# A change to a kernel

A Trainium2 kernel in raw Bass. Each change is traced through the code before it is run; then its result is given, and at the end why.

## The inputs

From the reference program:

~~~python
kernel_name = 'mk_gnn_preln_d4_gnn_r32_41b06c'
~~~

The reference program's inputs, by name, type and shape:

~~~text
x: float32 [3125, 96]
src: int32 [103125]
dst: int32 [103125]
edge_attr_64: float32 [103125, 64]
edge_weight: float32 [103125]
L1_gnn_W_e: float32 [256, 96]
L1_gnn_b_e: float32 [96]
L1_gnn_W_n: float32 [256, 96]
L1_gnn_b_n: float32 [96]
L2_gnn_W1: float32 [96, 96]
L2_gnn_b1: float32 [96]
L2_gnn_W2: float32 [96, 96]
L2_gnn_b2: float32 [96]
L2_gnn_gn1_w: float32 [96]
L2_gnn_gn1_b: float32 [96]
L2_gnn_gn1_a: float32 [96]
L2_gnn_gn2_w: float32 [96]
L2_gnn_gn2_b: float32 [96]
L2_gnn_gn2_a: float32 [96]
L3_gnn_W1: float32 [96, 96]
L3_gnn_b1: float32 [96]
L3_gnn_W2: float32 [96, 96]
L3_gnn_b2: float32 [96]
~~~

## The kernel

This version passes the check below. Parts that the changes do not touch are left out, as marked.

~~~python
from contextlib import ExitStack
import concourse.bass as bass
from concourse import mybir
F32, F16, BF16 = mybir.dt.float32, mybir.dt.float16, mybir.dt.bfloat16
I32, I16 = mybir.dt.int32, mybir.dt.int16
ALU = mybir.AluOpType
ACT = mybir.ActivationFunctionType
AX = mybir.AxisListType
P = 128
N, D, E, DE = 3125, 96, 103125, 64
NT = -(-N // P)
NP = NT * P
LAST = N - (NT - 1) * P
ET = 896
EG = ET // P
WIN = 8
NW = NP // WIN
WPT = P // WIN
WC = WIN * NT
CH = 4
FEW = CH - 1
GW = 4
NG = NW // GW
GT = 2 * (GW - 1) + CH
FRONT = 2 * (GW - 1)
SE = 6
NS = 135
TS = NS * SE
QW = 32
NO_NODE = 4000
H0 = 450
TCLAMP = -(-E // P)
ETC = TCLAMP + 16
ETB = TCLAMP + CH
ETK = FRONT + TCLAMP + GT + 2
NOCOL = -1.0
K_STEPS, ALPHA, BETA = 10, 0.1, 0.9
THETA = BETA ** K_STEPS + ALPHA * sum(BETA ** i for i in range(K_STEPS))
LN_EPS = 1e-5
USCALE = 64.0
RING = 5
EVAC0 = 7
TG = ((0, 7), (7, 13), (13, 19), (19, 25))
LOSCALE = 2048.0
class Scope:
    def __init__(self, nc, ctx, stage):
        self.nc, self.ctx, self.stage = nc, ctx, stage
    def sb(self, name, shape, dt):
        return self.ctx.enter_context(self.nc.sbuf_tensor(f"{self.stage}_{name}", shape, dt))
    def ps(self, name, shape, dt=F32):
        return self.ctx.enter_context(self.nc.psum_tensor(f"{self.stage}_{name}", shape, dt))
    def sem(self, name):
        return self.ctx.enter_context(self.nc.semaphore(f"{self.stage}_{name}"))
class Chain:
    def __init__(self, eng, sem):
        self.eng, self.sem, self.n = eng, sem, 0
    def __call__(self, ins):
        self.n += 1
        ins.then_inc(self.sem, 1)
        self.eng.wait_ge(self.sem, self.n)
def edge_ranges(nc, src_cols, dst_cols, dst_rows, w_cols, tab_d, tabs_d, base_d, row_d, pair_d, key, smod, weight, CT):
    with ExitStack() as ctx:
# ... lines 63 to 107 left out
        HALVES = (slice(0, H0), slice(H0, ET))
# ... lines 109 to 142 left out
        def _(act):
            def twice(a, column):
                nc.scalar.activation(pair[:, a, :, :], column.unsqueeze(2).to_broadcast([P, ETK, 2]), ACT.Copy).then_inc(s_part, 1)
            act.wait_ge(s_in[3], 16)
            twice(1, weight[:, :])
            act.wait_ge(s_rest, 1)
            twice(2, rest[:, 0, :])
            act.wait_ge(s_rest, 2)
            twice(3, rest[:, 1, :])
            act.wait_ge(s_smod, 1)
            twice(0, smod[:, :])
        @block.tensor
        def _(pe):
            for b in range(2):
                pe.wait_ge(s_diag, b + 1)
                flat = spread[:, b, :, :].rearrange("p c e -> p (c e)")
                for h, cols in enumerate(HALVES):
                    pe.matmul(bc[:, 2 * b + h, 0:cols.stop - cols.start], ones[:, :], flat[:, cols],
                              start=True, stop=True).then_inc(s_bc, 1)
        @block.vector
        def _(dve):
# ... lines 164 to 169 left out
            nc.vector.tensor_tensor(spread[:, 0, :, :], ident[:, :].unsqueeze(1).to_broadcast([P, EG, P]),
                                    least[:, :].unsqueeze(2).to_broadcast([P, EG, P]), ALU.mult).then_inc(s_diag, 1)
            do(nc.vector.tensor_reduce(most[:, :], rowsI[:, :, :], AX.X, ALU.max))
            nc.vector.tensor_tensor(spread[:, 1, :, :], ident[:, :].unsqueeze(1).to_broadcast([P, EG, P]),
                                    most[:, :].unsqueeze(2).to_broadcast([P, EG, P]), ALU.mult).then_inc(s_diag, 1)
            do(nc.vector.tensor_copy(rows16[:, :, :], rowsI[:, :, :]))
            dve.sem_inc(s_r16, 1)
# ... lines 177 to 223 left out
def build_matrices(nc, tab_d, pair_d, key, smod, weight, CT, indeg, C_d, W_d):
    NCOL = 3
    HALF = WC // 2
    with ExitStack() as ctx:
# ... lines 228 to 236 left out
        M = m.sb("M", [P, 2, CH, HALF, 2], BF16)
        S = m.sb("S", [P, 2, 4, GT, P // 2, 2], BF16)
# ... lines 239 to 266 left out
        def group_range(eng, regs, g):
            eng.load(regs, tab[0:1, bass.ds(g, 1), :])
            why = "edge_ranges clamps the tables"
            first = nc.s_assert_within(eng.snap(regs[0]), 0, FRONT + TCLAMP, skip_runtime_bounds_check_because=why)
            ends = [nc.s_assert_within(eng.snap(regs[1 + i]), 1, FRONT + TCLAMP + 1,
                                       skip_runtime_bounds_check_because=why) for i in range(GW)]
            return first, ends
        def group_over(eng, reg, g):
            eng.load([reg], tab[0:1, bass.ds(g, 1), GW + 1:GW + 2])
            return nc.s_assert_within(eng.snap(reg), 0, 2, skip_runtime_bounds_check_because="two flags")
        @block.gpsimd
        def _(pool):
# ... lines 279 to 290 left out
            def columns(b, g):
# ... lines 292 to 300 left out
                for odd in range(2):
                    pairs = kw[:, b, :, :, :].rearrange("p (i o) c z -> p i o c z", o=2)[:, :, odd, :, :]
                    at = bases[:, b, :].rearrange("p (i o) -> p i o", o=2)[:, :, odd]
                    nc.gpsimd.tensor_tensor(
                        pairs,
                        key[:, bass.ds(t + 2 * odd, 2 * CH)].rearrange("p (i c) -> p i c", c=CH).unsqueeze(3).to_broadcast([P, 2, CH, 2]),
                        at.unsqueeze(2).unsqueeze(3).to_broadcast([P, 2, CH, 2]), ALU.subtract).then_inc(s_cols, 1)
                pool.wait_ge(s_cols, n + 3)
                pool.sem_inc(s_taken, 1)
# ... lines 310 to 317 left out
            def columns(b, g):
                sp.load([reg], tab[0:1, bass.ds(g, 1), 0:1])
                t = nc.s_assert_within(sp.snap(reg), 0, FRONT + TCLAMP,
                                       skip_runtime_bounds_check_because="edge_ranges clamps the tables")
                sp.dma_start(sw[:, b, :, :, :].rearrange("p a t z -> p a (t z)"),
                             pair_d[:, :, bass.ds(t * 2, 2 * GT)]).then_inc(s_sw, 16)
# ... lines 324 to 351 left out
        def _(dve):
# ... lines 353 to 361 left out
            TILE = [P, GT, P // 2, 2]
            def sources(b, g):
                dve.wait_ge(s_sw, g * 16 + 16)
                nc.vector.tensor_tensor(S[:, bass.ds(b, 1), 0, :, :, :].rearrange("p o t a z -> p (o t) a z"),
                                        colsS[:, :, :].unsqueeze(1).to_broadcast(TILE),
                                        sw[:, bass.ds(b, 1), 0, :, :].rearrange("p o t z -> p (o t) z").unsqueeze(2).to_broadcast(TILE),
                                        ALU.is_equal).then_inc(s_hot, 1)
            def weighted(b, part, g):
                if part == 0:
                    dve.wait_ge(s_hot, g + 1)
                nc.vector.tensor_tensor(S[:, bass.ds(b, 1), 1 + part, :, :, :].rearrange("p o t a z -> p (o t) a z"),
                                        S[:, bass.ds(b, 1), 0, :, :, :].rearrange("p o t a z -> p (o t) a z"),
                                        sw[:, bass.ds(b, 1), 1 + part, :, :].rearrange("p o t z -> p (o t) z").unsqueeze(2).to_broadcast(TILE),
                                        ALU.mult)
            def targets(b, i, w, past):
                def onehots(first, end):
                    shape = [P, end - first, HALF, 2]
                    return nc.vector.tensor_tensor(
                        M[:, i % 2, first:end, :, :], colsM[:, :, :].unsqueeze(1).to_broadcast(shape),
                        kw[:, bass.ds(b, 1), i, first:end, :].rearrange("p o c z -> p (o c) z").unsqueeze(2).to_broadcast(shape),
                        ALU.is_equal)
                dve.wait_ge(s_built, w + 1)
                dve.sem_inc(s_taken, 1)
                with dve.If(past > 0):
                    onehots(FEW, CH)
                onehots(0, FEW).then_inc(s_made, 1)
            def one_more(b, i, t):
# ... lines 389 to 406 left out
                nc.vector.tensor_tensor(Sx[:, 1:4, :], Sx[:, 0, :].unsqueeze(1).to_broadcast([P, 3, P]),
                                        wx[:, :].unsqueeze(2).to_broadcast([P, 3, P]), ALU.mult).then_inc(s_xmade, 1)
            def group(b, g):
                past = group_over(dve, over, g)
# ... lines 411 to 447 left out
            def products(b, i, tiles):
                for u in tiles:
                    for part in range(4):
                        out = win[:, i, 0:WC] if part == 0 else win[:, i, WC:2 * WC]
                        mm = pe.matmul(out, S[:, b, part, 2 * i + u, :, :].rearrange("p a z -> p (a z)"),
                                       M[:, i % 2, u, :, :].rearrange("p a z -> p (a z)"),
                                       start=(u == 0 and part == 0), stop=(u == FEW - 1 and part in (0, 3)),
                                       skip_group_check=True)
                return mm
            def more_products(i):
                for part in range(4):
                    out = win[:, i, 0:WC] if part == 0 else win[:, i, WC:2 * WC]
                    mm = pe.matmul(out, Sx[:, part, :], Mx[:, :], start=False, stop=False, skip_group_check=True)
                return mm
            def turn(j, b):
                pe.wait_ge(s_ct, j * len(TG) + len(TG))
                pe.wait_ge(s_evac, j * (2 * WPT) + 2 * WPT + EVAC0 - 1)
                for g, (first, end) in enumerate(TG):
                    for k in range(first, end):
                        mm = pe.transpose(tp[:, g, k - first, :], Cblk[:, b, k, :], ident[:, :])
                    mm.then_inc(s_tp, 1)
# ... lines 469 to 497 left out
            def turned(j, g):
                first, end = TG[g]
                act.wait_ge(s_tp, j * len(TG) + g + 1)
                nc.scalar.activation(CT[:, bass.ds(j, 1), first * P:end * P],
                                     tp[:, g, 0:end - first, :].rearrange("p k d -> p (k d)").unsqueeze(1), ACT.Copy,
                                     accum_out=indeg[:, bass.ds(j * len(TG) + g, 1)]).then_inc(s_ct, 1)
            def node_tile(j, b, before):
                act.wait_ge(s_cst[b], (j - b) * 8 + 1)
                for u in range(WPT):
                    act.wait_ge(s_built, j * WPT + u + 3)
                    nc.scalar.activation(Cblk[:, b, :, u * WIN:(u + 1) * WIN],
                                         win[:, u % 4, 0:WC].rearrange("p (d k) -> p k d", d=WIN),
                                         ACT.Copy, scale=0.5).then_inc(s_evac, 1)
                    act.wait_ge(s_wst[u % 4], j * 64 + u // 4 * 16 + 1)
                    nc.scalar.activation(Wwin[:, u % 4, :], win[:, u % 4, WC:2 * WC], ACT.Copy).then_inc(s_evac, 1)
                    if before and u in (3, 5, 7, 9):
                        turned(j - 1, (u - 3) // 2)
# ... lines 515 to 521 left out
def layernorm_relu(nc, do, act_do, x, out, stat, scratch, eps=LN_EPS):
    mean, var, rstd = stat[:, 0, :], stat[:, 1, :], stat[:, 2, :]
    do(nc.vector.tensor_reduce(mean, x, AX.X, ALU.add))
    do(nc.vector.tensor_scalar(mean, mean, 1.0 / D, None, ALU.mult))
    do(nc.vector.tensor_tensor(out, x, mean.unsqueeze(2).to_broadcast([P, NT, D]), ALU.subtract))
    do(nc.vector.tensor_tensor(scratch, out, out, ALU.mult))
    do(nc.vector.tensor_reduce(var, scratch, AX.X, ALU.add))
    do(nc.vector.tensor_scalar(var, var, 1.0 / D, eps, ALU.mult, ALU.add))
    act_do()
    do(nc.vector.reciprocal(rstd, rstd))
    do(nc.vector.scalar_tensor_tensor(out, out, 0.0, rstd.unsqueeze(2).to_broadcast([P, NT, D]), ALU.max, ALU.mult))
def propagate(nc, x_in, CT, indeg, x_out_d):
    with ExitStack() as ctx:
# ... lines 535 to 538 left out
        U = m.sb("U", [P, 2, NT, 2, D], F16)
# ... lines 540 to 547 left out
        acc = m.ps("acc", [P, RING, 512])
# ... lines 549 to 556 left out
        s_acc = m.sem("products_done")
# ... lines 558 to 566 left out
        def _(sp):
            sp.dma_start(x[:, :, :], x_in.rearrange("(k p) f -> p k f", p=P)).then_inc(s_x, 16)
            sp.wait_ge(s_fin, NT)
            sp.dma_start(x_out_d.rearrange("(k p) f -> p k f", p=P), x[:, :, :]).then_inc(s_st, 16)
            sp.wait_ge(s_st, 16)
        @block.vector
        def _(dve):
            do = Chain(dve, s_v)
            def root(n):
                def wait():
                    dve.sem_inc(s_var, 1)
                    dve.wait_ge(s_root, n)
                return wait
# ... lines 580 to 599 left out
            def step(nxt, at, n):
                for k in range(NT):
                    dve.wait_ge(s_lo, n + k + 1 + RING)
                    nc.vector.tensor_tensor(s[:, k % RING, :], lo[:, k % RING, :], acc[:, k % RING, 0:D], ALU.add).then_inc(s_s, 1)
                    dve.wait_ge(s_s, n + k + 1 + RING)
                    if nxt is None:
                        nc.vector.scalar_tensor_tensor(x[:, k, :], s[:, k % RING, :], c[:, k:k + 1], x[:, k, :],
                                                       ALU.mult, ALU.add).then_inc(s_fin, 1)
                        continue
                    nc.vector.scalar_tensor_tensor(v[:, k % RING, :], s[:, k % RING, :], a[:, k:k + 1], g[:, k, :],
                                                   ALU.mult, ALU.add).then_inc(s_new, 1)
                    dve.wait_ge(s_hi, n + k + 1)
                    nc.vector.tensor_tensor(d[:, k % RING, :], v[:, k % RING, :], U[:, nxt, k, 0, :], ALU.subtract).then_inc(s_d, 1)
# ... lines 613 to 618 left out
        def _(act):
# ... lines 620 to 624 left out
            def step(nxt, n):
                for k in range(NT + 1):
                    if k < NT:
                        act.wait_ge(s_acc, n + k + 1)
                        nc.scalar.activation(lo[:, k % RING, :], acc[:, k % RING, D:2 * D], ACT.Copy,
                                             scale=1.0 / LOSCALE).then_inc(s_lo, 1)
                        if nxt is not None:
                            act.wait_ge(s_new, n + k + 1)
                            nc.scalar.activation(U[:, nxt, k, 0, :], v[:, k % RING, :], ACT.Copy).then_inc(s_hi, 1)
                    if k >= 1 and nxt is not None:
                        act.wait_ge(s_d, n + k)
                        nc.scalar.activation(U[:, nxt, k - 1, 1, :], d[:, (k - 1) % RING, :], ACT.Copy,
                                             scale=LOSCALE).then_inc(s_u, 1)
# ... lines 638 to 643 left out
        def _(pe):
# ... lines 645 to 652 left out
            def step(cur, n):
                for k in range(NT):
                    pe.wait_ge(s_lo, n + k + 1)
                    pe.wait_ge(s_s, n + k + 1)
                    for t in range(NT):
                        if k == 0:
                            pe.wait_ge(s_u, n + t + 1)
                        mm = pe.matmul(acc[:, k % RING, 0:2 * D], CT[:, t, k * P:(k + 1) * P],
                                       U[:, cur, t, :, :].rearrange("p a f -> p (a f)"),
                                       start=(t == 0), stop=(t == NT - 1))
                    mm.then_inc(s_acc, 1)
            for i in range(0, K_STEPS - 2, 2):
                for b in range(2):
# ... lines 666 to 668 left out
class EdgeStart:
    def __init__(self, aggT, dstF, dstI, ew, tab, base, slots, strides, offs, near, Wa, ident, srcs, hot, z, y, G):
        self.aggT, self.dstF, self.dstI, self.ew, self.tab, self.base = aggT, dstF, dstI, ew, tab, base
        self.slots, self.strides, self.offs, self.near = slots, strides, offs, near
        self.Wa, self.ident, self.srcs = Wa, ident, srcs
        self.hot, self.z, self.y, self.G = hot, z, y, G
def node_terms(nc, x_in, src_cols, dst_cols, w_cols, We, be, Wn, bn, tabs_d, base_d, P_d, Q3_d, x, start):
    D2 = 2 * D
    with ExitStack() as ctx:
# ... lines 678 to 684 left out
        W = m.sb("W", [D, 2, D2], F32)
# ... lines 686 to 689 left out
        Q3 = m.sb("Q3", [P, NT, 3, D2], BF16)
        tp = m.ps("tp", [P, 2, 512])
        prod = m.ps("prod", [P, 4, 512])
        s_x = m.sem("x_loaded")
        s_w = m.sem("weights_loaded")
# ... lines 695 to 712 left out
        def _(sp):
# ... lines 714 to 726 left out
            for q in range(5):
                t = slice(5 * q, 5 * q + 5)
                sp.wait_ge(s_P, 5 * q + 5)
                sp.dma_start(P_d.rearrange("(k p) f -> p k f", p=P)[:, t, :], Pn[:, t, :]).then_inc(s_st, 16)
# ... lines 731 to 736 left out
        def _(pool):
# ... lines 738 to 740 left out
            nc.gpsimd.iota(thirdI[:, :], pattern=[[0, 1]], base=0, channel_multiplier=43).then_inc(s_c, 1)
            nc.gpsimd.iota(start.slots[:, :], pattern=[[1, QW]], base=0, channel_multiplier=0, **small)
            nc.gpsimd.iota(start.strides[:, :], pattern=[[QW, NP // QW + 1]], base=0, channel_multiplier=0, **small)
            nc.gpsimd.memset(start.hot[:, :, :, :], 0.0)
            nc.gpsimd.memset(start.aggT[:, :], 0.0)
            nc.gpsimd.memset(start.z[:, :, :, :], 0.0)
# ... lines 747 to 752 left out
            nc.gpsimd.tensor_tensor(start.near[:, :].rearrange("p (s u) -> p s u", u=SE),
                                    start.dstF[:, :].rearrange("p (s u) -> p s u", u=SE),
                                    start.base[:, :].unsqueeze(2).to_broadcast([P, NS, SE]), ALU.subtract)
        @block.vector
        def _(dve):
            do = Chain(dve, s_v)
            def root():
                dve.sem_inc(s_var, 1)
                dve.wait_ge(s_root, 1)
# ... lines 762 to 772 left out
            for k in range(NT):
                dve.wait_ge(s_P, k + 1)
                nc.vector.tensor_tensor(Qf[:, k, :], prod[:, k % 4, D2:2 * D2], bias[:, :], ALU.add).then_inc(s_Q, 1)
                if k % 5 == 4:
                    dve.wait_ge(s_Q, k + 1)
                    q = slice(k - 4, k + 1)
                    do(nc.vector.tensor_copy(Q3[:, q, 0, :], Qf[:, q, :]))
                    do(nc.vector.tensor_tensor(Qf[:, q, :], Qf[:, q, :], Q3[:, q, 0, :], ALU.subtract))
# ... lines 781 to 784 left out
        def _(act):
            act.wait_ge(s_var, 1)
            nc.scalar.sqrt(stat[:, 2, :], stat[:, 1, :]).then_inc(s_root, 1)
            for k in range(NT + 1):
                if k < NT:
                    act.wait_ge(s_tp, k + 1)
                    nc.scalar.activation(hT[:, k % 2, :], tp[0:D, k % 2, 0:P], ACT.Copy).then_inc(s_hT, 1)
                if k >= 1:
                    act.wait_ge(s_pr, k)
                    nc.scalar.activation(Pn[:, k - 1, :], prod[:, (k - 1) % 4, 0:D2], ACT.Copy).then_inc(s_P, 1)
# ... lines 795 to 810 left out
def gated_edges(nc, x_in, src_cols, dst_cols, w_cols, attr, We, be, Wn, bn, tabs_d, base_d, row_d, P_d, Q3_d, x, wdeg):
    D2 = 2 * D
    QR = 3 * QW
    DG = D + 2
    with ExitStack() as ctx:
# ... lines 816 to 824 left out
        offs = m.sb("offs", [P, NS], F32)
        slots = m.sb("slots", [P, QW], F32)
        strides = m.sb("strides", [P, NP // QW + 1], F32)
        ident = m.sb("ident", [P, P], F32)
        Wa = m.sb("Wa", [DE, D2], F32)
        count = m.sb("count", [P, NT], F32)
        at = m.sb("at", [DE, 2, SE * P], F32)
        rows = m.sb("rows", [QR, 2, SE * P], I16)
        Qs = m.sb("Qs", [QR, 2, D2], BF16)
        Qx = m.sb("Qx", [QR, D2], BF16)
        R = m.sb("R", [P, 2, SE, D2], F32)
        hot = m.sb("hot", [P, 2, SE, QW], F32)
        hotx = m.sb("hotx", [P, SE, QW], F32)
        nearx = m.sb("nearx", [P, SE], F32)
        hotT = m.sb("hotT", [QR, 2, SE, P], BF16)
        hotTx = m.sb("hotTx", [QR, SE, P], BF16)
        offx = m.sb("offx", [QR, 1], F32)
        z = m.sb("z", [P, 2, SE, D2], F32)
        y = m.sb("y", [P, 2, SE, D2], F32)
        G = m.sb("G", [P, 2, SE, DG], F32)
        start = EdgeStart(aggT, dstF, dstI, ew, tab, base, slots, strides, offs, near, Wa, ident, srcs, hot, z, y, G)
        node_terms(nc, x_in, src_cols, dst_cols, w_cols, We, be, Wn, bn, tabs_d, base_d, P_d, Q3_d, x, start)
        zp = [m.ps(f"zp{h}", [P, SE, 256]) for h in range(2)]
        turn = [zp[h][:, :, :].rearrange("p (b u) f -> p b (u f)", u=2) for h in range(2)]
        acc = [m.ps(f"acc{h}", [P, 512]) for h in range(2)]
        s_at = [m.sem(f"attributes_loaded{h}") for h in range(2)]
        s_rows = [m.sem(f"target_rows_loaded{h}") for h in range(2)]
        s_Qs = [m.sem(f"target_terms_loaded{h}") for h in range(2)]
        s_R = [m.sem(f"source_terms_gathered{h}") for h in range(2)]
        s_taken = m.sem("waits_taken")
        s_hot = m.sem("onehots_made")
        s_hT = m.sem("turned_onehots_made")
        s_att = m.sem("attribute_products_done")
        s_z = m.sem("z_summed")
        s_add = m.sem("z_out")
        s_abs = m.sem("magnitudes_made")
        s_e = m.sem("exponentials_made")
        s_l = m.sem("logarithms_made")
        s_ms = m.sem("gate_log_and_message_made")
        s_g = m.sem("gates_made")
        s_G = m.sem("gated_messages_made")
        s_seg = m.sem("step_aggregated")
        s_acc = m.sem("sums_accumulated")
        s_xoff = m.sem("more_targets_offset")
        s_xT = m.sem("more_turned_onehots_made")
# ... lines 870 to 881 left out
        def step_base(eng, reg):
            return nc.s_assert_within(eng.snap(reg), 0, N - 1, skip_runtime_bounds_check_because=why)
        def step_ranges(eng, reg):
            return nc.s_assert_within(eng.snap(reg), 1, NP // QW, skip_runtime_bounds_check_because=why)
        def two_steps(eng, old, new, s):
            for a, b in zip(old, new):
                eng.reg_mov(a, b)
            if isinstance(s, int) and s == NS - 1:
                eng.load(new[0:2], tab[0:1, s + 2, :])
            else:
                eng.load(new, tab[0:1, bass.ds(s + 2, 2), :])
        def past(b, v):
            return nc.s_assert_within(b + v * QW, 0, N - 1, skip_runtime_bounds_check_because=why)
        @block.sync
        def _(sp):
# ... lines 897 to 926 left out
        def _(pool):
            for s in range(NS):
                h = s % 2
                pool.wait_ge(s_add, s + 1)
                for u in range(SE):
                    nc.gpsimd.indirect_dma_start(
                        R[:, h, u, :], None, P_d,
                        bass.IndirectOffsetOnAxis(ap=srcs[:, s * SE + u:s * SE + u + 1], axis=0)).then_inc(s_R[h], 16)
        @block.vector
        def _(dve):
# ... lines 937 to 944 left out
            def turned(h, s, turn):
                dve.wait_ge(s_rows[h], turn * 16 + 16)
                nc.vector.tensor_scalar(hotT[:, h, :, :].rearrange("p u e -> p (u e)"), rows[:, h, :],
                                        offs[0:QR, bass.ds(s, 1)], None, ALU.is_equal).then_inc(s_hT, 1)
            def more_turned(h, s):
                n = step_ranges(dve, new[2 * h + 1])
                with dve.If(n > 1):
                    with dve.Fori(1, n, 1) as v:
                        dve.wait_ge(s_xz, dve.snap(more_t) + 1)
                        dve.reg_add(more_t, more_t, 1)
                        nc.vector.tensor_tensor(offx[:, :], offs[0:QR, bass.ds(s, 1)], strides[0:QR, bass.ds(v, 1)],
                                                ALU.add).then_inc(s_xoff, 1)
                        dve.wait_ge(s_xoff, dve.snap(more_t))
                        nc.vector.tensor_scalar(hotTx[:, :, :].rearrange("p u e -> p (u e)"), rows[:, h, :],
                                                offx[:, :], None, ALU.is_equal).then_inc(s_xT, 1)
                    dve.wait_ge(s_xz, dve.snap(more_t) + 1)
                    dve.sem_inc(s_taken, 1)
                dve.sem_inc(s_xend, 1)
            def onehots(h, s):
                nc.vector.tensor_copy(G[:, h, :, D:D + 1], ew[:, bass.ds(s * SE, SE)].unsqueeze(2))
                nc.vector.tensor_tensor(hot[:, h, :, :], slots[:, :].unsqueeze(1).to_broadcast([P, SE, QW]),
                                        near[:, bass.ds(s * SE, SE)].unsqueeze(2).to_broadcast([P, SE, QW]),
                                        ALU.is_equal).then_inc(s_hot, 1)
            def add(h, s, turn):
                dve.wait_ge(s_R[h], (turn * 16 + 16) * SE)
                dve.wait_ge(s_z, s + 3)
                nc.vector.tensor_tensor(zp[h][:, :, 0:D2], zp[h][:, :, 0:D2], R[:, h, :, :], ALU.add).then_inc(s_add, 1)
            def logs(h, s):
                dve.wait_ge(s_l, s + 2)
                nc.vector.scalar_tensor_tensor(z[:, h, :, D:], zp[h][:, :, D:D2], 0.0, y[:, h, :, D:],
                                               ALU.max, ALU.add)
                nc.vector.scalar_tensor_tensor(z[:, h, :, 0:D], zp[h][:, :, 0:D], 0.0, y[:, h, :, 0:D],
                                               ALU.min, ALU.subtract).then_inc(s_ms, 1)
            def gated(h, s):
                dve.wait_ge(s_g, s + 3)
                nc.vector.tensor_tensor(G[:, h, :, 0:D], y[:, h, :, 0:D], z[:, h, :, D:],
                                        ALU.mult).then_inc(s_G, 1)
            def accumulate(h, s, regs):
                b = step_base(dve, regs[2 * h])
                n = step_ranges(dve, regs[2 * h + 1])
                dve.wait_ge(s_seg, s + 3)
                dve.wait_ge(s_acc, s + 4)
                into = aggT[:, bass.ds(b, QW)]
                nc.vector.tensor_tensor(into, into, acc[h][0:DG, 0:QW], ALU.add).then_inc(s_acc, 1)
                first = s * SE
                if not isinstance(s, int):
                    first = nc.s_assert_within(first, 0, TS - SE,
                                               skip_runtime_bounds_check_because="one range before the first step")
                with dve.If(n > 1):
                    with dve.Fori(1, n, 1) as v:
                        dve.reg_add(more_a, more_a, 1)
                        nc.vector.tensor_tensor(nearx[:, :], near[:, bass.ds(first, SE)],
                                                strides[:, bass.ds(v, 1)].to_broadcast([P, SE]), ALU.subtract).then_inc(s_xnear, 1)
                        dve.wait_ge(s_xnear, dve.snap(more_a))
                        nc.vector.tensor_tensor(hotx[:, :, :], slots[:, :].unsqueeze(1).to_broadcast([P, SE, QW]),
                                                nearx[:, :].unsqueeze(2).to_broadcast([P, SE, QW]),
                                                ALU.is_equal).then_inc(s_xhot, 1)
                        dve.wait_ge(s_xseg, dve.snap(more_a))
                        more = aggT[:, bass.ds(past(b, v), QW)]
                        nc.vector.tensor_tensor(more, more, acc[h][0:DG, 0:QW], ALU.add).then_inc(s_xacc, 1)
                        dve.wait_ge(s_xacc, dve.snap(more_a))
                        dve.sem_inc(s_taken, 1)
            def step(h, s, turn, last):
                gated(h, s - 2)
                if h == 0:
                    two_steps(dve, old, new, s)
                more_turned(h, s)
                add(h, s, turn)
                if not last:
                    turned(1 - h, s + 1, turn + h)
                logs(1 - h, s - 1)
                accumulate(h, s - 2, old)
                onehots(h, s)
            do(nc.vector.memset(zp[1][:, :, 0:D2], 0.0))
            turned(0, 0, 0)
            with dve.Fori(0, NS // 2) as pair:
                for h in range(2):
                    step(h, pair * 2 + h, pair, False)
            step(0, NS - 1, NS // 2, True)
            gated(1, NS - 2)
            logs(0, NS - 1)
            accumulate(1, NS - 2, old)
            gated(0, NS - 1)
            accumulate(0, NS - 1, new)
            dve.sem_inc(s_whole, 1)
            for q in range(5):
                k = slice(5 * q, 5 * q + 5)
                cnt = count[:, k]
                sums = turn[q // 3][:, q % 3, 0:5 * DG].rearrange("p (k f) -> p k f", f=DG)
                into = z[:, 0, :, :].rearrange("p u f -> p (u f)")[:, 0:5 * D].rearrange("p (k f) -> p k f", f=D)
                dve.wait_ge(s_turn, q + 1)
                do(nc.vector.tensor_copy(wdeg[:, k], sums[:, :, D]))
                do(nc.vector.tensor_scalar(cnt, sums[:, :, D + 1], 1.0, None, ALU.max))
                do(nc.vector.reciprocal(cnt, cnt))
                do(nc.vector.tensor_tensor(into, sums[:, :, 0:D], cnt.unsqueeze(2).to_broadcast([P, 5, D]), ALU.mult))
                do(nc.vector.tensor_tensor(x[:, k, :], x[:, k, :], into, ALU.add))
        @block.scalar
        def _(act):
            act.preload_act_table_set("natural_log_exp_and_others")
            act.sem_inc(s_l, 1)
            act.sem_inc(s_g, 1)
            def gates(h, s):
                act.wait_ge(s_ms, s + 4)
                nc.scalar.activation(y[:, h, :, 0:D], z[:, h, :, 0:D], ACT.Exp).then_inc(s_g, 1)
            def magnitude(h, s):
                act.wait_ge(s_add, s + 3)
                nc.scalar.activation(y[:, h, :, :], zp[h][:, :, 0:D2], ACT.Abs).then_inc(s_abs, 1)
            def softplus(h, s):
                act.wait_ge(s_abs, s + 1)
                nc.scalar.activation(y[:, h, :, :], y[:, h, :, :], ACT.Exp, scale=-1.0).then_inc(s_e, 1)
                act.wait_ge(s_e, s + 1)
                nc.scalar.activation(y[:, h, :, :], y[:, h, :, :], ACT.Ln, bias=1.0).then_inc(s_l, 1)
            def step(h, s):
                magnitude(h, s)
                gates(1 - h, s - 1)
                softplus(h, s)
            with act.Fori(0, NS // 2) as pair:
                for h in range(2):
                    step(h, pair * 2 + h)
            step(0, NS - 1)
            gates(0, NS - 1)
        @block.tensor
        def _(pe):
            pe.sem_inc(s_add, 2)
            pe.sem_inc(s_ms, 2)
            pe.sem_inc(s_att, 2)
            pe.sem_inc(s_z, 2)
            pe.sem_inc(s_hT, 2)
            pe.sem_inc(s_xend, 2)
            pe.sem_inc(s_xz, 1)
            pe.sem_inc(s_acc, 2)
            pe.sem_inc(s_hot, 2)
            old = [pe.alloc_register(f"pe_old{r}") for r in range(4)]
# ... lines 1078 to 1093 left out
                mm.then_inc(s_att, 1)
                with pe.If(n > 1):
                    with pe.Fori(1, n, 1):
                        pe.reg_add(more_q, more_q, 1)
                        pe.wait_ge(s_xT, pe.snap(more_q))
                        pe.wait_ge(s_xQ, pe.snap(more_q) * 16)
                        for u in range(SE):
                            mm = pe.matmul(out[u], hotTx[:, u, :], Qx[:, :], start=False, stop=False,
                                           skip_group_check=True)
                        mm.then_inc(s_xz, 1)
                pe.wait_ge(s_hT, s + 3)
                pe.wait_ge(s_Qs[h], turn * 16 + 16)
                for u in range(SE):
                    mm = pe.matmul(out[u], hotT[:, h, u, :], Qs[:, h, :], start=False, stop=True, skip_group_check=True)
                mm.then_inc(s_z, 1)
            def aggregate(h, s, regs):
                n = step_ranges(pe, regs[2 * h + 1])
                pe.wait_ge(s_hot, s + 3)
                pe.wait_ge(s_acc, s + 3)
                pe.wait_ge(s_G, s + 3)
                for u in range(SE):
                    mm = pe.matmul(acc[h][0:DG, 0:QW], G[:, h, u, :], hot[:, h, u, :], start=(u == 0), stop=(u == SE - 1))
                mm.then_inc(s_seg, 1)
                with pe.If(n > 1):
                    with pe.Fori(1, n, 1):
                        pe.reg_add(more_s, more_s, 1)
                        pe.wait_ge(s_xhot, pe.snap(more_s))
                        for u in range(SE):
                            mm = pe.matmul(acc[h][0:DG, 0:QW], G[:, h, u, :], hotx[:, u, :], start=(u == 0),
                                           stop=(u == SE - 1))
                        mm.then_inc(s_xseg, 1)
            def step(h, s, turn):
                sums(h, s, turn)
                aggregate(h, s - 2, old)
            with pe.Fori(0, NS // 2) as pair:
                for h in range(2):
                    step(h, pair * 2 + h, pair)
            step(0, NS - 1, NS // 2)
            aggregate(1, NS - 2, old)
            aggregate(0, NS - 1, new)
            pe.wait_ge(s_acc, NS + 4)
            pe.wait_ge(s_whole, 1)
            for k in range(NT):
# ... lines 1137 to 1141 left out
def residual_gcn(nc, x, C_d, layers):
    with ExitStack() as ctx:
        m = Scope(nc, ctx, "layer2")
        C = m.sb("C", [P, NT, NT, P], F16)
        h = m.sb("h", [P, NT, D], F32)
        cv = m.sb("cv", [P, NT, D], F32)
        U = m.sb("U", [P, NT, 3, D], BF16)
        ident = m.sb("ident", [P, P], F32)
        mask = m.sb("mask", [P, 2, P], F32)
        W = m.sb("W", [D, 2, D], F32)
# ... lines 1152 to 1158 left out
        sd = m.sb("sd", [P, D], F32)
        tp = m.ps("tp", [P, 4, 512])
        acc = m.ps("acc", [P, 4, 512])
        tot = tp[:, 2:4, :]
        s_par = m.sem("parameters_loaded")
# ... lines 1164 to 1177 left out
        s_u2 = m.sem("third_parts_made")
        s_acc = m.sem("aggregates_done")
        s_p2 = m.sem("third_sums_out")
        s_cv = m.sem("conv_tiles_made")
# ... lines 1182 to 1186 left out
        NL = len(layers)
        @block.sync
        def _(sp):
            for i, (w, b, gw, gb, ga) in enumerate(layers):
                sp.dma_start(W[:, i, :], w).then_inc(s_par, 16)
                for q, vct in enumerate((b, gw, gb, ga)):
                    sp.dma_start(vec[:, i, q, :], vct.rearrange("(o f) -> o f", o=1).to_broadcast([P, D])).then_inc(s_par, 16)
            for j in range(NT):
                sp.dma_start(C[:, j, :, :].rearrange("p k d -> p (k d)"), C_d[j, :, :]).then_inc(s_C[j // 5], 16)
        @block.gpsimd
        def _(pool):
            nc.gpsimd.iota(mask[:, 0, :], pattern=[[1, P]], base=0, channel_multiplier=0,
                           allow_small_or_imprecise_dtypes=True).then_inc(s_c, 1)
            nc.gpsimd.iota(mask[:, 1, :], pattern=[[0, P]], base=0, channel_multiplier=1,
                           allow_small_or_imprecise_dtypes=True).then_inc(s_c, 1)
        @block.vector
        def _(dve):
            do = Chain(dve, s_v)
            def root(n):
                def wait():
                    dve.sem_inc(s_var, 1)
                    dve.wait_ge(s_root, n)
                return wait
# ... lines 1210 to 1215 left out
            for i in range(NL):
# ... lines 1217 to 1229 left out
                for j in range(NT):
                    dve.wait_ge(s_p2, base + j + 1)
                    do(nc.vector.scalar_tensor_tensor(part[:, j % 2, :], acc[:, j % 4, D:2 * D], 2.0,
                                                      part[:, j % 2, :], ALU.mult, ALU.add))
                    do(nc.vector.scalar_tensor_tensor(part[:, j % 2, :], acc[:, j % 4, 0:D], 2.0,
                                                      part[:, j % 2, :], ALU.mult, ALU.add))
                    nc.vector.tensor_tensor(cv[:, j, :], part[:, j % 2, :], vec[:, i, 0, :], ALU.add).then_inc(s_cv, 1)
                dve.wait_ge(s_sum, i + 1)
                do(nc.vector.scalar_tensor_tensor(mu[:, :], tot[:, 0, 0:D], 1.0 / N, vec[:, i, 3, :], ALU.mult, ALU.mult))
                do(nc.vector.tensor_tensor(cv[:, :, :], cv[:, :, :], mu[:, :].unsqueeze(1).to_broadcast([P, NT, D]), ALU.subtract))
                dve.sem_inc(s_xc, 1)
                dve.wait_ge(s_sqs, (i + 1) * 5)
# ... lines 1242 to 1244 left out
                do(nc.vector.tensor_tensor(sd[:, :], sd[:, :], vec[:, i, 1, :], ALU.mult))
                do(nc.vector.tensor_tensor(cv[:, :, :], cv[:, :, :], sd[:, :].unsqueeze(1).to_broadcast([P, NT, D]), ALU.mult))
                do(nc.vector.tensor_tensor(cv[:, :, :], cv[:, :, :], vec[:, i, 2, :].unsqueeze(1).to_broadcast([P, NT, D]), ALU.add))
                do(nc.vector.scalar_tensor_tensor(h[:, :, :], cv[:, :, :], 0.0, h[:, :, :], ALU.max, ALU.add))
            do(nc.vector.tensor_tensor(x[:, :, :], x[:, :, :], h[:, :, :], ALU.add))
        @block.scalar
        def _(act):
            act.wait_ge(s_var, 1)
            nc.scalar.sqrt(stat[:, 2, :], stat[:, 1, :]).then_inc(s_root, 1)
            for i in range(NL):
# ... lines 1255 to 1265 left out
                for j in range(NT):
                    act.wait_ge(s_acc, base + j + 1)
                    if base + j >= 2:
                        act.wait_ge(s_cv, base + j - 1)
                    nc.scalar.activation(part[:, j % 2, :], acc[:, j % 4, 2 * D:3 * D], ACT.Copy,
                                         scale=2.0).then_inc(s_p2, 1)
                act.wait_ge(s_xc, i + 1)
# ... lines 1273 to 1277 left out
        def _(pe):
            pe.wait_ge(s_id, 1)
            pe.wait_ge(s_par, 16 * 5 * NL)
            for i in range(NL):
# ... lines 1282 to 1292 left out
                for j in range(NT + 2):
                    if j < NT:
# ... lines 1295 to 1298 left out
                        for k in range(NT):
                            if j == 0:
                                pe.wait_ge(s_u2, base + k + 1)
                            mm = pe.matmul(acc[:, j % 4, 0:3 * D], C[:, j, k, :],
                                           U[:, k, :, :].rearrange("p a f -> p (a f)"),
                                           start=(k == 0), stop=(k == NT - 1))
                        mm.then_inc(s_acc, 1)
                    if j >= 2:
                        t = j - 2
# ... lines 1308 to 1311 left out
                for q in range(5):
# ... lines 1313 to 1317 left out
                    mm.then_inc(s_sqs, 1)
def stream_plan(orders, slots):
    holder, last, uses, loads = [None] * slots, [None] * slots, [], []
    for u, j in enumerate(j for order in orders for j in order):
        hit = j in holder
        if not hit:
            s = holder.index(None) if None in holder else min(range(slots), key=lambda q: last[q])
            loads.append((j, s, last[s]))
            holder[s] = j
        s = holder.index(j)
        last[s] = u
        uses.append((j, s, not hit))
    return uses, loads
def weighted_gcn(nc, x, W_d, wdeg, layers, out):
    RW = 9
    RT = 3
    KA = 16
    orders = (list(range(NT)), list(range(NT))[::-1])
    uses, loads = stream_plan(orders, RW)
    with ExitStack() as ctx:
# ... lines 1338 to 1341 left out
        V = m.sb("V", [P, NT, D], F32)
        ident = m.sb("ident", [P, P], F32)
        colno = m.sb("colno", [P, P], F32)
        W = m.sb("W", [D, 2, D], F32)
# ... lines 1346 to 1353 left out
        acc = m.ps("acc", [P, 4, 512])
# ... lines 1355 to 1367 left out
        s_acc = m.sem("aggregates_done")
# ... lines 1369 to 1374 left out
        NL = len(layers)
        GROUPS = NT // 5
# ... lines 1377 to 1380 left out
        def group(g):
            return slice(NT - 5 * (g + 1), NT - 5 * g)
# ... lines 1383 to 1398 left out
        def _(pool):
            nc.gpsimd.iota(colno[:, :], pattern=[[1, P]], base=0, channel_multiplier=0,
                           allow_small_or_imprecise_dtypes=True).then_inc(s_c, 1)
            nc.gpsimd.iota(ident[:, :], pattern=[[0, P]], base=0, channel_multiplier=1,
                           allow_small_or_imprecise_dtypes=True).then_inc(s_c, 1)
        @block.vector
        def _(dve):
            do = Chain(dve, s_v)
            def root(n):
                def wait():
                    dve.sem_inc(s_var, 1)
                    dve.wait_ge(s_root, n)
                return wait
# ... lines 1412 to 1424 left out
            def by_source(u):
                j, s, load = uses[u]
                if load:
                    dve.wait_ge(s_W[s], landed[u])
                if u >= RT:
                    dve.wait_ge(s_acc, u - RT + 1)
                nc.vector.tensor_copy(turn[:, u % RT, KA:, :],
                                      ring[:, s, :, KA:].rearrange("p d k -> p k d")).then_inc(s_turn2, 1)
# ... lines 1433 to 1442 left out
            for i in range(NL):
# ... lines 1444 to 1451 left out
                for n, j in enumerate(orders[i]):
                    dve.wait_ge(s_acc, base + n + 1)
                    if n + RT < NT:
                        by_source(base + n + RT)
# ... lines 1456 to 1467 left out
        def _(act):
# ... lines 1469 to 1472 left out
            def by_source(u):
                j, s, load = uses[u]
                if load:
                    act.wait_ge(s_W[s], landed[u])
                if u >= RT:
                    act.wait_ge(s_acc, u - RT + 1)
                nc.scalar.activation(turn[:, u % RT, 0:KA, :], ring[:, s, :, 0:KA].rearrange("p d k -> p k d"),
                                     ACT.Copy).then_inc(s_turn, 1)
            for i in range(NL):
# ... lines 1482 to 1486 left out
                for n in range(RT, NT + RT):
                    if n < NT:
                        by_source(i * NT + n)
                    if i == 1 and (n - RT) % 5 == 4:
                        g = (n - RT) // 5
                        act.wait_ge(s_exp, 2 * g + 1)
                        nc.scalar.activation(ex[:, :, :], h[:, group(g), :], ACT.Exp).then_inc(s_e, 1)
                        act.wait_ge(s_exp, 2 * g + 2)
                        nc.scalar.activation(stat[:, 2, group(g)], stat[:, 1, group(g)], ACT.Ln).then_inc(s_e, 1)
        @block.tensor
        def _(pe):
            pe.wait_ge(s_par, 16 * 2 * NL)
            for i in range(NL):
# ... lines 1500 to 1510 left out
                for n in range(NT):
# ... lines 1512 to 1515 left out
                    for k in range(NT):
                        if n == 0:
                            pe.wait_ge(s_V, base + k + 1)
                        mm = pe.matmul(acc[:, n % 4, 0:D], turn[:, (base + n) % RT, k, :], V[:, k, :],
                                       start=(k == 0), stop=(k == NT - 1))
                    mm.then_inc(s_acc, 1)
def gnn(nc, x, src_cols, dst_cols, dst_rows, attr, w_cols, We, be, Wn, bn, W1, b1, W2, b2,
        g1w, g1b, g1a, g2w, g2b, g2a, V1, c1, V2, c2, out):
    tab_d = nc.dram_tensor("group_table", [P, GW + 2], I16, kind="Internal").ap()
    pair_d = nc.dram_tensor("edge_pairs", [P, 4, 2 * ETK], BF16, kind="Internal").ap()
    tabs_d = nc.dram_tensor("step_table", [1, NS + 2, 2], I16, kind="Internal").ap()
    base_d = nc.dram_tensor("step_bases", [P, NS], F32, kind="Internal").ap()
    Q3_d = nc.dram_tensor("target_terms", [NP, 6 * D], BF16, kind="Internal").ap()
    C_d = nc.dram_tensor("C_blocks", [NT, P, NP], F16, kind="Internal").ap()
    W_d = nc.dram_tensor("W_blocks", [NT, P, NP], F32, kind="Internal").ap()
    row_d = nc.dram_tensor("target_rows", [1, ET * P], I16, kind="Internal").ap()
    P_d = nc.dram_tensor("source_terms", [NP, 2 * D], F32, kind="Internal").ap()
    x1_d = nc.dram_tensor("x_after_layer0", [NP, D], F32, kind="Internal").ap()
    with ExitStack() as outer:
        o = Scope(nc, outer, "graph")
        indeg = o.sb("indeg", [P, NT * len(TG)], F32)
        CT = o.sb("CT", [P, NT, NP], F16)
# ... lines 1538 to 1552 left out
def kernel(x, src, dst, edge_attr_64, edge_weight, L1_gnn_W_e, L1_gnn_b_e, L1_gnn_W_n, L1_gnn_b_n,
# ... lines 1554 to 1558 left out
    def padded(a, n, value=0):
        a = np.asarray(a)
        out = np.full((n,) + a.shape[1:], value, a.dtype)
        out[:len(a)] = a
        return out
    def columns(a):
        return np.ascontiguousarray(a.reshape(ET, P)[:ETC].T)
# ... lines 1566 to 1581 left out
    for name, a in arrays.items():
        a = arrays[name] = np.ascontiguousarray(a)
        args[name] = nc.dram_tensor(f"in_{name}", a.shape, mybir.dt.from_np(a.dtype), kind="ExternalInput").ap()
    out = nc.dram_tensor("out", (NP, D), F32, kind="ExternalOutput").ap()
# ... lines 1586 to 1589 left out
~~~

## The check

Each version is built for the chip and then run in the instruction-level simulator with its race detector on. The run must end, and the outputs must be finite and agree with the reference within bounds. A version can fail by a data race, a semaphore race, a deadlock, NaN or inf, wrong values, a read of memory that it has not written, or a refusal by the build. The simulator fills memory that was never written with NaN and refuses most reads of bytes that still belong to an earlier tile.

## Change 1, to the kernel above

~~~diff
--- before.py
+++ after.py
@@ -847,6 +847,9 @@
         zp = [m.ps(f"zp{h}", [P, SE, 256]) for h in range(2)]
         turn = [zp[h][:, :, :].rearrange("p (b u) f -> p b (u f)", u=2) for h in range(2)]
         acc = [m.ps(f"acc{h}", [P, 512]) for h in range(2)]
+        gate = (acc[0][:, QW:QW + 5 * D].rearrange("p (u f) -> p u f", f=D), acc[1][:, QW:QW + D].unsqueeze(1))
+        slot = acc[1][:, QW + D:2 * QW + D]
+        TILES = (slice(0, 5), slice(5, SE))
         s_at = [m.sem(f"attributes_loaded{h}") for h in range(2)]
         s_rows = [m.sem(f"target_rows_loaded{h}") for h in range(2)]
         s_Qs = [m.sem(f"target_terms_loaded{h}") for h in range(2)]
@@ -962,7 +965,7 @@
                 dve.sem_inc(s_xend, 1)
             def onehots(h, s):
                 nc.vector.tensor_copy(G[:, h, :, D:D + 1], ew[:, bass.ds(s * SE, SE)].unsqueeze(2))
-                nc.vector.tensor_tensor(hot[:, h, :, :], slots[:, :].unsqueeze(1).to_broadcast([P, SE, QW]),
+                nc.vector.tensor_tensor(hot[:, h, :, :], slot.unsqueeze(1).to_broadcast([P, SE, QW]),
                                         near[:, bass.ds(s * SE, SE)].unsqueeze(2).to_broadcast([P, SE, QW]),
                                         ALU.is_equal).then_inc(s_hot, 1)
             def add(h, s, turn):
@@ -977,7 +980,8 @@
                                                ALU.min, ALU.subtract).then_inc(s_ms, 1)
             def gated(h, s):
                 dve.wait_ge(s_g, s + 3)
-                nc.vector.tensor_tensor(G[:, h, :, 0:D], y[:, h, :, 0:D], z[:, h, :, D:],
+                nc.vector.tensor_tensor(G[:, h, TILES[0], 0:D], gate[0], z[:, h, TILES[0], D:], ALU.mult)
+                nc.vector.tensor_tensor(G[:, h, TILES[1], 0:D], gate[1], z[:, h, TILES[1], D:],
                                         ALU.mult).then_inc(s_G, 1)
             def accumulate(h, s, regs):
                 b = step_base(dve, regs[2 * h])
@@ -1009,13 +1013,16 @@
                 if h == 0:
                     two_steps(dve, old, new, s)
                 more_turned(h, s)
+                logs(1 - h, s - 1)
                 add(h, s, turn)
                 if not last:
                     turned(1 - h, s + 1, turn + h)
-                logs(1 - h, s - 1)
                 accumulate(h, s - 2, old)
                 onehots(h, s)
             do(nc.vector.memset(zp[1][:, :, 0:D2], 0.0))
+            do(nc.vector.tensor_copy(slot, slots[:, :]))
+            do(nc.vector.memset(acc[0][:, QW:], 0.0))
+            do(nc.vector.memset(acc[1][:, QW:QW + D], 0.0))
             turned(0, 0, 0)
             with dve.Fori(0, NS // 2) as pair:
                 for h in range(2):
@@ -1045,7 +1052,8 @@
             act.sem_inc(s_g, 1)
             def gates(h, s):
                 act.wait_ge(s_ms, s + 4)
-                nc.scalar.activation(y[:, h, :, 0:D], z[:, h, :, 0:D], ACT.Exp).then_inc(s_g, 1)
+                nc.scalar.activation(gate[0], z[:, h, TILES[0], 0:D], ACT.Exp)
+                nc.scalar.activation(gate[1], z[:, h, TILES[1], 0:D], ACT.Exp).then_inc(s_g, 1)
             def magnitude(h, s):
                 act.wait_ge(s_add, s + 3)
                 nc.scalar.activation(y[:, h, :, :], zp[h][:, :, 0:D2], ACT.Abs).then_inc(s_abs, 1)
@@ -1055,8 +1063,8 @@
                 act.wait_ge(s_e, s + 1)
                 nc.scalar.activation(y[:, h, :, :], y[:, h, :, :], ACT.Ln, bias=1.0).then_inc(s_l, 1)
             def step(h, s):
+                gates(1 - h, s - 1)
                 magnitude(h, s)
-                gates(1 - h, s - 1)
                 softplus(h, s)
             with act.Fori(0, NS // 2) as pair:
                 for h in range(2):
~~~

### Trace

1. The diff, hunk by hunk.
 - Names: `gate[0]` is `acc[0][:, 32:512]` as five tiles of 96. `gate[1]` is `acc[1][:, 32:128]`. `slot` is `acc[1][:, 128:160]`. `TILES` splits SE=6 into 5+1.
 - `onehots`: the VectorE comparison reads `slot` (bank of `acc[1]`) instead of SBUF `slots`.
 - `gated`: two VectorE products read `gate[0]` and `gate[1]` instead of `y[:, h, :, 0:D]`. The second increments `s_G`.
 - DVE `step`: `logs(1 - h, s - 1)` moves ahead of `add` and `turned`.
 - DVE prologue: a copy into `slot` and memsets of `acc[0][:, 32:]` and `acc[1][:, 32:128]`.
 - `gates`: two ScalarE Exp writes, to both `acc` banks. The second increments `s_g`.
 - ACT `step`: `gates(1 - h, s - 1)` moves ahead of `magnitude(h, s)`.

2. Shapes and space. `acc[h]` is 512 fp32, so 2 KiB and one bank. 32 + 5·96 = 512 fits exactly in `acc[0]`. In `acc[1]`, 32+96 = 128 and 128+32 = 160. Each `zp[h]` is 6·256·4 = 6144 bytes, three banks. Six plus two make eight banks, as before, and no allocation is added.

3. Operand legality. `gated` has one PSUM input (`gate`) and one SBUF input (`z`). `onehots` has `slot` in PSUM and `near` in SBUF. The Trainium skill on PSUM allows VectorE one PSUM tensor input, which both satisfy. All PSUM writes by ScalarE and VectorE are fp32. `gate[1]` is [P,1,96], matching `z[:, h, 5:6, D:]`. Nothing here is refused by the rules known.

4. First reads. Step 0 `gated(0, -2)` reads both gates; the prologue memsets `acc[0][:, 32:512]` and `acc[1][:, 32:128]` first, each through `do`, which waits. `slot` is copied before `onehots(0, 0)`. ACT's first `gates(1, -1)` waits `s_ms` >= 3. PE gives 2, and `logs(1, -1)`, after the prologue, gives the third. Initialisation is covered.

5. Does `start=(u == 0)` of the aggregate destroy the gate data? `first_mm` clears only the written bits over the bank, not data. The gates are never matmul targets, and the aggregate's own 32 columns are rewritten by its group. Values survive.

6. Single-buffered gate: can `gates(s-1)` overwrite it before `gated(s-2)` reads it? In DVE step s the order is `gated(s-2)`, `more_turned`, `logs(s-1)`. `gates(s-1)` waits `s_ms` >= s+3, which is exactly the increment of that `logs` (2 from PE, then one each for steps 0..s). VectorE is strict FIFO, and the write follows the read. For s=10 the threshold is 13, and 2+11 = 13. The bytes of the gate are ordered.

7. Deadlock through the moves? `logs(s-1)` waits `s_l` >= s+1, produced by `softplus(s-1)` in ACT step s-1 (1 initial plus s). ACT step s waits `s_ms` from that `logs`, then `magnitude` waits `s_add` from `add(s)`, which waits only `s_R` and `s_z`. In the last step, s=134, `gates(133)` brings `s_g` to 1+135 = 136, and `gated(1, 133)` needs 136. After `logs(0, 134)` `s_ms` is 2+136 = 138, and `gates(0, 134)` needs 138. There is no cycle.

8. PE versus VectorE in the `acc` banks. `aggregate(h, s-2)` waits `s_G` >= s+1, which `gated(s-2)` of DVE step s reaches, so the reads of `gate` precede it. `onehots(s)` reads `slot` after `accumulate(s-2)` has waited `s_seg` >= s+1 and, for extra ranges, `s_xseg`. The next aggregate needs `gated(s-1)` in DVE step s+1, behind `onehots(s)`. This pair is ordered.

9. PE versus ScalarE. The question is what separates `aggregate(h, s-2)` from `gates(1-h, s-1)`. Take s=10, h=0.
 - PE: `aggregate(0, 8)` waits `s_hot` >= 11, `s_acc` >= 11, `s_G` >= 11, then writes `acc[0][0:98, 0:32]`.
 - DVE step 10: `gated(0, 8)` makes `s_G` 11; then `logs(1, 9)` makes `s_ms` 13. Between them there is no wait on `s_seg`.
 - ACT: `gates(1, 9)` waits only `s_ms` >= 13, then writes `acc[0][:, 32:512]` and `acc[1][:, 32:128]`.
 Both the PE matmuls and the ScalarE Exp follow `gated(0, 8)` with nothing between them, in the same bank `acc[0]` and in all four quadrants. Columns are disjoint, but the skill's PSUM page says two engines in one bank and quadrant collide whatever the columns.

10. Could an unprinted wait at the head of `sums` close this? `aggregate` is printed in full. `sums(s)` waiting for `gates(s-1)` is impossible with those unchanged lines: in the passing code `gates(s-1)` needed `logs(s-1)`, which stood after `add(s)`, which waits `s_z` from `sums(s)`. That would have been a cycle. The other direction needs DVE or ACT to wait for the step's aggregate before `gates`. ACT has only `s_ms`, and DVE has only `s_g`, `s_l` and the `more_turned` waits (`s_xz`, `s_xoff`), all unrelated to `s_seg`. The pair remains unordered.

11. ScalarE versus VectorE. After `logs(1, 9)` DVE goes on with `add(0, 10)`, `turned`, `accumulate(0, 8)`, which reads `acc[0][0:98, 0:32]`, and `onehots(0, 10)`, which reads `slot` in `acc[1]`. None waits `s_g` for `gates(1, 9)`; that wait (`s_g` >= 12) comes in `gated(1, 9)` of DVE step 11. So ScalarE's writes to both banks are also unordered with these reads. The long `add` may usually let the Exp finish first, but that is timing, not a wait. `magnitude(10)` follows `gates(9)` but signals `s_abs` only to ACT itself on the printed lines, so it does not protect `accumulate(8)`.

12. The old code kept the gates in SBUF `y`, so ScalarE never entered the `acc` banks and needed no such wait. The Exp target is new in that bank, while the waits were carried over unchanged.

13. Weighing. Shapes, initial contents, semaphore counts and arithmetic all hold, and no hang appears. The fault is the missing order between ScalarE's gate writes and both PE's aggregate and VectorE's `accumulate`/`onehots` in the same banks and quadrants, from the first steps on. An ordering-based detector should report a PSUM bank conflict before any value matters. The remaining doubt is whether disjoint columns with favourable timing escape it.

Verdict before the run: it fails with a data race (chance of passing: 14 in 100).

### Result

The version failed with a data race.

~~~text
PsumBankConflict: PSUM bank conflict (core 0): Activation WRITE(layer1_acc0) and the earlier PE WRITE(layer1_acc0) both use PSUM bank 6, partitions 0-31, and nothing orders them: the earlier instruction is PE instruction #12913 and engine Activation is only synchronized with PE instructions through #12898.
Prior Instruction I-19800 :  PE Matmult out=[dt.float32@layer1_acc0_set:[[512, 98], [1, 32]]] in=[dt.float32@layer1_hot_set+64:[[384, 128], [1, 32]], dt.float32@layer1_G_set+196:[[1176, 128], [1, 98]]] start_tensor_calc=False stop_tensor_calc=False tile_size=(128, 128) tile_position=(0, 0) 
Current Instruction I-19670 : ACT Activation wait:S[layer1_gate_log_and_message_made]>=R[Activation_tmp_19667] out=[dt.float32@layer1_acc0_set+32:[[512, 128], [1, 480]]] in=[dt.float32@layer1_z_set+1152:[[2304, 128], [192, 5], [1, 96]], 0, 1, 0] func=ActivationFunctionType.Exp 
~~~

## Trying a fix

Step 9 found this fault: the message's Activation WRITE(layer1_acc0), waiting only on `layer1_gate_log_and_message_made` (`s_ms`), meets the PE WRITE(layer1_acc0), instruction #12913, in bank 6, with Activation synchronized only through #12898. The repair orders the gate writes behind `accumulate` and `onehots`, tail included.

~~~diff
--- before.py
+++ after.py
@@ -1030,6 +1030,6 @@
             step(0, NS - 1, NS // 2, True)
             gated(1, NS - 2)
+            accumulate(1, NS - 2, old)
             logs(0, NS - 1)
-            accumulate(1, NS - 2, old)
             gated(0, NS - 1)
             accumulate(0, NS - 1, new)
@@ -1064,4 +1064,5 @@
                 nc.scalar.activation(y[:, h, :, :], y[:, h, :, :], ACT.Ln, bias=1.0).then_inc(s_l, 1)
             def step(h, s):
+                act.wait_ge(s_hot, s + 3)
                 gates(1 - h, s - 1)
                 magnitude(h, s)
~~~

Two initial counts plus `onehots` of steps 0 to s make s + 3, so the gate write follows `accumulate(h, s - 2)`, its extra ranges and the `slot` read. In the tail `logs(0, NS - 1)` now signals behind `accumulate(1, NS - 2, old)`. The last loop threshold is 137, exactly reached. The new wait could close a cycle, but `add(s)` and PE's aggregate need only earlier ScalarE steps on printed lines. Left-out waits in `sums` remain the main doubt. Chance of passing: 87 in 100.

The patched version passed the check.

The run confirms that the patched version builds, ends and shows no race; it was not run on a chip. The patch cures the fault: the Exp writes stay in PSUM but wait for `onehots(s)`, so their overlap with `add(s)` and `accumulate` is given up. Neither hunk was tested alone. The forecast's "last loop threshold is 137" is wrong: the loop ends at 136, and 137 belongs to the `step(0, NS - 1)` after it.

## Why change 1 failed

By the Trainium skill's PSUM page, two engines in one bank and quadrant need an order, even at disjoint columns. Before the change, SBUF `y` held the gates, so ScalarE never entered an `acc` bank.

If the accesses overlap on a chip, the hardware raises `PSUM_COLLISION`, and colliding ScalarE writes are mostly dropped. This kernel was not run on a chip.

The trace in hindsight. The trace's forecast was right, and step 9 decided it. Its counts recount correctly for s=10: `s_G` reaches 11 and `s_ms` reaches 13.

Step 10 rested on left-out lines at the head of `sums`. Its cycle argument holds, and the message agrees that no order reached the matmul. The result also settles step 13's doubt about disjoint columns.

Step 11's second pair, ScalarE's gate writes against the reads in `accumulate` and `onehots`, is not named by the message. The patched version orders it too: in each step the Exp waits for `onehots(s)`, and in the tail `logs(0, NS - 1)` signals only behind `accumulate(1, NS - 2, old)`.

To carry over. When an engine's output moves from SBUF into spare columns of a PSUM accumulator bank, list every other engine's access to that bank and quadrant, and find the wait that orders each pair. When a wait is added inside a loop, recount it for the steps after the loop, where the increment that it counts may not come.
